# Two windowed-attention transformer layers with relative position bias, eight images

A Trainium2 kernel in raw Bass, and a series of changes to it. Each change is traced through the code, then its result is given.

Every engine runs the same schedule through run: iteration i walks twelve slots, and in each slot calls each of the engine's steps for images i - 2, i - 1, i and i + 1 at t = slot + 24, slot + 12, slot and slot - 12. The counter n runs over 16 image passes, eight per layer, and par = n % 2 picks one of two stack buffers. TensorE forms the projections, transposes and products in PSUM, ScalarE and VectorE copy them out and do the softmax, normalisation and Gelu work, and GpSimd handles biases and the padded keys of the 14-wide windows. FP32R operands are split into a high and a low half to keep precision. Each engine's queue is in order, and counted semaphores, such as s_tr at HEADS * n + h + 1, order the engines against each other.

## The inputs

The reference program's inputs, by name, type and shape:

~~~text
x: float32 [8, 16, 16, 192]
L0_conv_qkv_w: float32 [192, 576]
L0_conv_qkv_b: float32 [576]
L0_conv_proj_w: float32 [192, 192]
L0_conv_proj_b: float32 [192]
L0_conv_rel_pos_h: float32 [27, 16]
L0_conv_rel_pos_w: float32 [27, 16]
L0_conv_norm1_w: float32 [192]
L0_conv_norm1_b: float32 [192]
L0_conv_norm2_w: float32 [192]
L0_conv_norm2_b: float32 [192]
L0_conv_fc1_w: float32 [192, 768]
L0_conv_fc1_b: float32 [768]
L0_conv_fc2_w: float32 [768, 192]
L0_conv_fc2_b: float32 [192]
L1_conv_ln1_g: float32 [192]
L1_conv_ln1_b: float32 [192]
L1_conv_w_qkv: float32 [192, 576]
L1_conv_b_qkv: float32 [576]
L1_conv_w_proj: float32 [192, 192]
L1_conv_b_proj: float32 [192]
L1_conv_rel_pos_h: float32 [27, 16]
L1_conv_rel_pos_w: float32 [27, 16]
L1_conv_ln2_g: float32 [192]
L1_conv_ln2_b: float32 [192]
L1_conv_w_fc1: float32 [192, 768]
L1_conv_b_fc1: float32 [768]
L1_conv_w_fc2: float32 [768, 192]
L1_conv_b_fc2: float32 [192]
~~~

## The kernel

This version passes the check below. Parts that the changes do not touch are left out, as marked.

~~~python
from contextlib import ExitStack
import concourse.bass as bass
from concourse import mybir
F32 = mybir.dt.float32
F32R = mybir.dt.float32r
ALU = mybir.AluOpType
ACT = mybir.ActivationFunctionType
AX = mybir.AxisListType.X
P = 128
IMAGES, SIDE, D = 8, 16, 192
TOK = SIDE * SIDE
TILES = TOK // P
HEADS = 12
HD = D // HEADS
WS = 14
EDGE = SIDE - WS
MLP = 4 * D
MC = MLP // P
LO = D - P
QKV = 3 * D
WCOLS = 2 * D + 2 * P
GH = HEADS // 2
GF = GH * HD
GR = GH * WS
VW = HD + 1
NSEG = 3
NEG = -1.0e30
SETUP_DVE = 2 * 3
STACK_SETUP = 2 * (TILES + 1)
ZEROED = 2 + 2 + 2
COLS = 4 + 4 + MC + 2
V_LOADS = 16 * 2 * 3
W_LOADS = 16 * 2 * 5
STACK_ON_DVE = [h % 3 == 1 for h in range(HEADS)]
EPS = (1e-5, 1e-6)
R_QLO, R_RHI, R_RLO, R_MASK, R_MAX = 2 * HD, 3 * HD, 3 * HD + 2 * WS, 3 * HD + 4 * WS, 3 * HD + 4 * WS + 4
KROWS = 3 * HD
LAYER_IN = ["qkv_w", "qkv_b", "proj_w", "proj_b", "fc1_w", "fc2_w", "fc2_b"]
CONSTS = ["ident", "key_rows", "query_mask", "pad_mask", "head_mask"]
def build(nc, x, layers, const, out):
    x_t = x.rearrange("b h w d -> (b h w) d").rearrange("(t p) d -> p t d", p=P)
    out_t = out.rearrange("b h w d -> (b h w) d").rearrange("(t p) d -> p t d", p=P)
    with ExitStack() as ctx:
        def sb(name, shape, dt=F32):
            return ctx.enter_context(nc.sbuf_tensor(name, shape, dt))
        def sem(name):
            return ctx.enter_context(nc.semaphore(name))
        X = sb("X", [P, IMAGES * TILES, D])
# ... lines 49 to 57 left out
        w1_hi, w1_lo = sb("w1_hi", [P, 2, MLP], F32R), sb("w1_lo", [P, 2, MLP], F32R)
        wp, w2, qkvb, pb, b2, columns, n1, n2, b1, rel, rel_heads, kb, kb_blocks = ([] for _ in range(13))
        for L in range(2):
            wp.append(sb(f"wp{L}", [P, 2, D]))
            w2.append(sb(f"w2{L}", [P, MC, D]))
            qkvb.append(sb(f"qkvb{L}", [P, QKV]))
            pb.append(sb(f"pb{L}", [P, D]))
# ... lines 65 to 84 left out
        RW = 2 * HEADS * WS + HEADS
# ... lines 86 to 105 left out
        NP = 2
# ... lines 107 to 111 left out
        def bank(name):
            return ctx.enter_context(nc.psum_tensor(name, [P, 512], F32))
        FB = bank("front")
        TB, QB = bank("stack_transposes"), bank("by_query")
        KB = [bank(f"by_key{i}") for i in range(2)]
        VB = bank("times_v")
        BB = [bank(f"back{i}") for i in range(2)]
        def fc1_psum(m):
            return BB[(1, 0, 1)[m // 2]][:, (m % 2) * TOK:(m % 2 + 1) * TOK]
        s_x0, s_x, s_const = sem("x0_loaded"), sem("x_loaded"), sem("const_loaded")
# ... lines 122 to 160 left out
        def settle(eng, n):
            if not isinstance(n, int):
                eng.nop(nofuse=True)
        def x_slot(n0, n):
            return X[:, bass.ds((n - n0) * TILES, TILES), :] if not isinstance(n, int) \
                else X[:, (n - n0) * TILES:(n - n0 + 1) * TILES, :]
        def run(eng, *steps):
            def iteration(i, items):
                for slot in range(HEADS):
                    for step in steps:
                        for d in items:
                            n, L, par = i(d)
                            step(n, L, par, slot - HEADS * d)
            def static(i):
                items = [d for d in (-2, -1, 0, 1) if 0 <= i + d < 2 * IMAGES]
                iteration(lambda d: (i + d, (i + d) // IMAGES, (i + d) % 2), items)
            for i in range(-1, 3):
                static(i)
            for L in range(2):
                first = IMAGES * L + 3
                with eng.Fori(0, (IMAGES - 4) // 2, 1) as j:
                    for odd in range(2):
                        iteration(lambda d: (j * 2 + (first + odd + d), L, (first + odd + d) % 2), (-2, -1, 0, 1))
                for i in range(first + IMAGES - 4, first + IMAGES if L == 0 else 2 * IMAGES + 2):
                    static(i)
        def peeled(n):
            return isinstance(n, int)
        def from_second(n):
            return not peeled(n) or n >= 2
        block = ctx.enter_context(nc.Block())
        @block.sync
        def _(sp):
            def load_wqkv(L):
                w = layers[L]["qkv_w"]
                sp.dma_start(wqkv_in[:, 0, 0:QKV], w[0:P, :]).then_inc(s_wx, 16)
                sp.dma_start(wqkv_in[0:LO, 1, 0:QKV], w[P:D, :]).then_inc(s_wx, 16)
                sp.dma_start(wqkv_in[LO:P, 1, 0:QKV], w[P:D, :]).then_inc(s_wx, 16)
            def load_w1(L):
                w = layers[L]["fc1_w"]
                sp.dma_start(w1_in[:, 0, :], w[0:P, :]).then_inc(s_wy, 16)
                sp.dma_start(w1_in[0:LO, 1, :], w[P:D, :]).then_inc(s_wy, 16)
                sp.dma_start(w1_in[LO:P, 1, :], w[P:D, :]).then_inc(s_wy, 16)
            sp.dma_start(x_slot(0, 0), x_t[:, 0:TILES, :]).then_inc(s_x0, 16)
            load_wqkv(0)
            for name, tile in zip(CONSTS, (ident, key_rows, query_mask, pad_mask, head_mask)):
                sp.dma_start(tile[:], const[name]).then_inc(s_const, 16)
            for L in range(2):
                p = layers[L]
                sp.dma_start(qkvb[L][:, :], p["qkv_b"].unsqueeze(0).broadcast_to([P, QKV])).then_inc(s_vec, 16)
                sp.dma_start(rel[L][:, :, :], p["rel"]).then_inc(s_vec, 16)
                sp.dma_start(columns[L][:, :], p["columns"]).then_inc(s_vec, 16)
            sp.dma_start(X[:, TILES:, :], x_t[:, TILES:, :]).then_inc(s_x, 16)
            load_w1(0)
            for L in range(2):
                p = layers[L]
                for tile, name in ((pb[L], "proj_b"), (b2[L], "fc2_b")):
                    sp.dma_start(tile[:, :], p[name].unsqueeze(0).broadcast_to([P, D])).then_inc(s_w, 16)
                sp.dma_start(wp[L][:, 0, :], p["proj_w"][0:P, :]).then_inc(s_w, 16)
                sp.dma_start(wp[L][0:LO, 1, :], p["proj_w"][P:D, :]).then_inc(s_w, 16)
                sp.dma_start(w2[L][:, :, :], p["fc2_w"].rearrange("(m f) n -> f m n", f=P)).then_inc(s_w, 16)
            sp.wait_ge(s_wxl, 1)
            sp.wait_ge(s_wxh, 1)
            load_wqkv(1)
            def stack_neg_top(n, L, par, t):
                if t == 13:
                    sp.wait_ge(s_nto, n + 1)
                    settle(sp, n)
                    sp.wait_ge(s_s, HEADS * (n + 1))
                    settle(sp, n)
                    for part in range(2):
                        sp.dma_start(q_stack[par][R_MAX + part:R_MAX + part + 1, :, :].bitcast(F32),
                                     neg_top_t[part * HEADS:(part + 1) * HEADS, :].bitcast(F32)).then_inc(s_nd, 16)
            def store(n, L, par, t):
                if t == 35 and peeled(n) and n == 0:
                    sp.wait_ge(s_wyl, 1)
                    sp.wait_ge(s_wyh, 1)
                    load_w1(1)
                if t == 35 and L == 1:
                    sp.wait_ge(s_xm, n + 1)
                    settle(sp, n)
                    dst = out_t[:, bass.ds((n - IMAGES) * TILES, TILES), :] if not peeled(n) \
                        else out_t[:, (n - IMAGES) * TILES:(n - IMAGES + 1) * TILES, :]
                    sp.dma_start(dst, x_slot(IMAGES, n)).then_inc(s_out, 16)
            run(sp, stack_neg_top, store)
            sp.wait_ge(s_out, 16 * IMAGES)
        @block.gpsimd
        def _(pool):
# ... lines 248 to 253 left out
            def constant_rows(par):
                for a in range(TILES):
                    pool.tensor_copy(q_stack_tok[par][:, a, :, R_MASK:R_MASK + 4],
                                     query_mask[:, a, :].unsqueeze(1).broadcast_to([P, HEADS, 4])).then_inc(s_stack0, 1)
                pool.tensor_copy(k_stack[par][:, :, :],
                                 key_rows[:, :].unsqueeze(1).broadcast_to([P, HEADS, TOK])).then_inc(s_stack0, 1)
            def rstd(i, n):
                pool.wait_ge(n_var[i], n + 1)
                pool.wait_ge(n_hat[i], n)
                settle(pool, n)
                pool.tensor_tensor(norm_rstd[i][:, :], norm_var[i][:, :], minus_half[:, :],
                                   ALU.pow).then_inc(n_rstd[i], 1)
            def add_bias(L, n, bias, done):
                xs = x_slot(IMAGES * L, n)
                pool.tensor_tensor(xs, xs, bias[:, :].unsqueeze(1).broadcast_to([P, TILES, D]),
                                   ALU.add).then_inc(done, 1)
            def split_weights(L):
# ... lines 271 to 279 left out
            def split_w1(L):
                pool.wait_ge(s_wy, 48 * (L + 1))
                pool.wait_ge(s_f1, MC * IMAGES * L)
                pool.tensor_copy(w1_hi[:, :, :], w1_in[:, :, :]).then_inc(s_wyh, 1)
                pool.wait_ge(s_wyh, L + 1)
                pool.tensor_tensor(w1_lo[:, :, :], w1_in[:, :, :], w1_hi[:, :, :].bitcast(F32),
                                   ALU.subtract).then_inc(s_wyl, 1)
            def biases_and_pads(n, L, par, t):
                if t == -11 and peeled(n) and n < 2:
                    constant_rows(n)
                if t == -12 and peeled(n) and n == IMAGES:
                    split_weights(1)
                if t == 24 and peeled(n) and n == IMAGES:
                    split_w1(1)
                if t == 0:
                    pool.wait_ge(n_hat[0], n + 1)
                    pool.wait_ge(s_w, W_LOADS)
                    settle(pool, n)
                    add_bias(L, n, pb[L], s_xb)
                if t == 1:
                    pool.wait_ge(s_pmax, n + 1)
                    pool.wait_ge(s_psum, n)
                    settle(pool, n)
                    for a in range(TILES):
                        src = rel_tok[:, a, 0:2 * HEADS * WS].rearrange("p (h k) -> p h k", k=WS)
                        dst = pad_e[:, a * 2 * HEADS:(a + 1) * 2 * HEADS, :]
                        for s, (lo, hi) in enumerate(((0, EDGE), (EDGE, WS))):
                            m = seg_max[s][:, a, :, :].rearrange("p w h -> p (w h)").unsqueeze(2)
                            last = pool.tensor_tensor(dst[:, :, lo:hi], src[:, :, lo:hi],
                                                      m.broadcast_to([P, 2 * HEADS, hi - lo]), ALU.subtract)
                    last.then_inc(s_psub, 1)
                if t == 2:
                    pool.wait_ge(s_qkvo, 3 * (n + 1))
                    if from_second(n):
                        pool.wait_ge(s_av, HEADS * (n - 1))
                    settle(pool, n)
                    pool.tensor_copy(v_ones[par][:, :, :, 0:HD],
                                     v_new[:, :, :].rearrange("p a (h c) -> p a h c", c=HD)).then_inc(s_v, 1)
                if t == 4:
                    pool.wait_ge(s_psum, n + 1)
                    pool.wait_ge(s_wsub, n)
                    pool.wait_ge(s_wmul, n)
                    settle(pool, n)
                    for seg, (hs, ws) in enumerate(((0, 1), (1, 1), (1, 0))):
                        pool.tensor_tensor(pad_max[:, seg, :, :], seg_max[hs][:, :, 0, :], seg_max[ws][:, :, 1, :],
                                           ALU.add)
                        last = pool.tensor_tensor(pad_prod[:, seg, :, :], seg_sum[hs][:, :, 0, :],
                                                  seg_sum[ws][:, :, 1, :], ALU.mult)
                    last.then_inc(s_pcomb, 1)
                if t == 5:
                    pool.wait_ge(s_pcomb, n + 1)
                    settle(pool, n)
                    flat = pad_max[:, :, :, :].rearrange("p s a h -> p s (a h)")
                    pool.tensor_tensor(flat, flat, pad_mask[:, :, :], ALU.add).then_inc(s_pmask, 1)
                    pool.wait_ge(s_pmask, n + 1)
                    settle(pool, n)
                    pool.tensor_tensor(pad_max[:, :, :, :], pad_max[:, :, :, :],
                                       rel_tok[:, :, 2 * HEADS * WS:RW].unsqueeze(1).broadcast_to(
                                           [P, NSEG, TILES, HEADS]), ALU.add).then_inc(s_pqb, 1)
# ... lines 339 to 375 left out
            def roots(n, L, par, t):
                if t == -12:
                    rstd(0, n)
                if t == 29:
                    rstd(1, n)
            run(pool, biases_and_pads, roots)
        @block.scalar
        def _(act):
            act.wait_ge(s_wxs, 1)
            act.wait_ge(s_zero, ZEROED)
            act.activation(wqkv_hi[:, :, :], wqkv_in[:, :, :], ACT.Copy).then_inc(s_wxh, 1)
            def affine(i, n, L, bank):
                act.wait_ge(n_tr[i], n + 1)
                act.wait_ge(n_hi[i], n)
                act.wait_ge(n_lo[i], n)
                act.wait_ge(s_vec, V_LOADS)
                norm = (n1, n2)[i][L]
                for c in range(2):
                    last = act.activation(xn[i][:, c, :], bank[:, c * TOK:(c + 1) * TOK], ACT.Identity,
                                          bias=norm[:, c, 1:2], scale=norm[:, c, 0:1])
                last.then_inc(n_aff[i], 1)
            def exps(n, L, par, t):
                h = t - 14
                if 0 <= h < HEADS:
                    act.wait_ge(s_st, HEADS * n + h + 1)
                    if not (peeled(n) and n == 0) or h >= NP:
                        act.wait_ge(s_av, HEADS * n + h - NP + 1)
                    act.activation(probs[h % NP][:, :, :], KB[h % 2][:, :].rearrange("p (k t) -> p k t", k=2),
                                   ACT.Exp).then_inc(s_ex, 1)
            def chain(n, L, par, t):
                if t == -10:
                    affine(0, n, L, FB)
                if t == -5:
                    act.wait_ge(s_qt, n + 1)
                    act.wait_ge(s_rel, 2 * n)
                    act.wait_ge(s_rt, TILES * n)
                    act.activation(q_t[:, :, :], FB[0:GF, :].rearrange("p (g t) -> p g t", g=2),
                                   ACT.Copy).then_inc(s_qto, 1)
                if t in (-4, -3):
                    w = t + 4
                    act.wait_ge(s_rel, 2 * n + w + 1)
                    act.wait_ge(s_rt, TILES * n)
                    act.activation(rel_t[:, w, :, :].rearrange("p g (r c) -> p g r c", c=SIDE),
                                   FB[0:GR, :].rearrange("p (g r c) -> p g r c" if w == 0 else "p (g c r) -> p g r c",
                                                         g=2, r=SIDE), ACT.Copy).then_inc(s_relo, 1)
                if t in (-2, -1):
                    a = t + 2
                    if a == 0:
                        act.wait_ge(s_pqb, n)
                        act.wait_ge(s_rlo, TILES * n)
                        act.wait_ge(s_psub, n)
                    act.wait_ge(s_rt, TILES * n + a + 1)
                    act.activation(rel_tok[:, a, 0:4 * GR].rearrange("p (x h k) -> p x h k", h=GH, k=WS),
                                   FB[:, 0:4 * GR].rearrange("p (x k h) -> p x h k", h=GH, k=WS), ACT.Copy)
                    act.activation(rel_tok[:, a, 4 * GR:RW], FB[:, 4 * GR:RW], ACT.Copy).then_inc(s_rto, 1)
                if t == 2:
                    act.wait_ge(s_psub, n + 1)
                    act.activation(pad_e[:, :, :], pad_e[:, :, :], ACT.Exp).then_inc(s_pexp, 1)
                if t == 14:
                    act.wait_ge(s_wsub, n + 1)
                    act.activation(pad_w[:, :, :], pad_w[:, :, :], ACT.Exp).then_inc(s_wexp, 1)
                if t == 3 and peeled(n) and n == 0:
                    act.wait_ge(s_wy, 48)
                    act.activation(w1_hi[:, :, :], w1_in[:, :, :], ACT.Copy).then_inc(s_wyh, 1)
                if t == 28:
                    act.wait_ge(s_at, n + 1)
                    act.wait_ge(s_pr, n)
                    act.activation(att_t[:, 0, :], BB[0][:, 0:TOK], ACT.Copy)
                    act.activation(att_t[0:LO, 1, :], BB[0][0:LO, TOK:2 * TOK], ACT.Copy).then_inc(s_ato, 1)
                if t == 31:
                    affine(1, n, L, BB[0])
                if t == 33:
                    for m in range(MC):
                        act.wait_ge(s_f1, MC * n + 2 * (m // 2) + 2)
                        act.wait_ge(s_f2, TILES * n)
                        act.activation(hid[:, m, :], fc1_psum(m), ACT.Gelu,
                                       bias=b1[L][:, m:m + 1]).then_inc(s_ge, 1)
            def stacks(n, L, par, t):
                if 0 <= t < HEADS and not STACK_ON_DVE[t]:
                    h = t
                    act.wait_ge(s_tr, HEADS * n + h + 1)
                    act.wait_ge(s_stack0, STACK_SETUP)
                    if from_second(n):
                        act.wait_ge(s_st, HEADS * (n - 2) + h + 1)
                    act.activation(q_stack[par][:, h, :], TB[:, 0:TOK], ACT.Copy)
                    act.activation(k_stack[par][0:KROWS, h, :], TB[0:KROWS, TOK:2 * TOK],
                                   ACT.Copy).then_inc(s_sta, 1)
                if t == 13:
                    act.wait_ge(s_nt, n + 1)
                    act.wait_ge(s_nd, 32 * n)
                    act.activation(neg_top_t[:, :], BB[1][0:2 * HEADS, 0:TOK], ACT.Copy).then_inc(s_nto, 1)
            run(act, exps, chain, stacks)
        @block.vector
        def _(dve):
            for par in range(2):
                dve.memset(q_stack_tok[par][:, :, :, :].bitcast(F32), 0.0).then_inc(s_zero, 1)
            dve.wait_ge(s_wx, 48)
            dve.tensor_scalar(wqkv_in[:, :, D:2 * D], wqkv_in[:, :, D:2 * D], HD ** -0.5, None,
                              ALU.mult).then_inc(s_wxs, 1)
            def setup_vectors():
                dve.wait_ge(s_vec, V_LOADS)
# ... lines 477 to 507 left out
            def norm_hat(i, n, L):
# ... lines 509 to 517 left out
                last.then_inc(n_hat[i], 1)
            def split_norm(i, n):
                dve.wait_ge(n_aff[i], n + 1)
                dve.wait_ge(s_qkv if i == 0 else s_f1, (3 if i == 0 else MC) * n)
                dve.tensor_copy(xn_hi[i][:, :, :], xn[i][:, :, :]).then_inc(n_hi[i], 1)
                dve.wait_ge(n_hi[i], n + 1)
                dve.tensor_tensor(xn_lo[i][:, :], xn[i][:, 0, :], xn_hi[i][:, 0, :].bitcast(F32), ALU.subtract)
                dve.tensor_tensor(xn_hi[i][LO:P, 1, :], xn[i][LO:P, 1, :], xn_hi[i][LO:P, 1, :].bitcast(F32),
                                  ALU.subtract).then_inc(n_lo[i], 1)
            def split_rel(n, par, a):
                dve.wait_ge(s_rto, TILES * n + a + 1)
                rows = q_stack_tok[par][:, a, :, R_RHI:R_RLO].rearrange("p h (w k) -> p w h k", w=2)
                low = q_stack_tok[par][:, a, :, R_RLO:R_MASK].rearrange("p h (w k) -> p w h k", w=2)
                src = rel_tok[:, a, 0:2 * HEADS * WS].rearrange("p (w h k) -> p w h k", w=2, k=WS)
                dve.tensor_copy(rows, src).then_inc(s_rhi, 1)
                dve.wait_ge(s_rhi, TILES * n + a + 1)
                dve.tensor_tensor(low, src, rows.bitcast(F32), ALU.subtract).then_inc(s_rlo, 1)
            def chain(n, L, par, t):
# ... lines 536 to 539 left out
                if t in (-8, -7):
# ... lines 541 to 543 left out
                    if a == 0:
                        dve.wait_ge(s_qkh, n)
                        dve.wait_ge(s_qkl, n)
                        dve.wait_ge(s_qt, n)
                    dve.tensor_tensor(qk[:, a, :], FB[:, 0:2 * D], qkvb[L][:, 0:2 * D], ALU.add).then_inc(s_qkvo, 1)
                if t == -6:
                    dve.wait_ge(s_qkv, 3 * (n + 1))
                    dve.wait_ge(s_v, n)
                    dve.tensor_tensor(v_new[:, :, :],
                                      FB[:, :].rearrange("p (a f) -> p a f", a=TILES)[:, :, 0:D],
                                      qkvb[L][:, 2 * D:QKV].unsqueeze(1).broadcast_to([P, TILES, D]),
                                      ALU.add).then_inc(s_qkvo, 1)
# ... lines 556 to 559 left out
                    for a in range(TILES):
                        dve.tensor_copy(
                            q_stack_tok[par][:, a, :, 0:2 * HD].rearrange("p h (t c) -> p h t c", t=2),
                            qk[:, a, 0:D].rearrange("p (h c) -> p h c", c=HD).unsqueeze(2)
                            .broadcast_to([P, HEADS, 2, HD]))
                    k_in = qk[:, :, D:2 * D].rearrange("p a (h c) -> p a h c", c=HD)
                    for at in (0, 2 * HD):
                        last = dve.tensor_copy(k_stack_tok[par][:, :, :, at:at + HD], k_in)
                    last.then_inc(s_qkh, 1)
                if t == -5:
                    dve.wait_ge(s_qkh, n + 1)
                    dve.tensor_tensor(
                        q_stack_tok[par][:, :, :, R_QLO:R_QLO + HD],
                        qk[:, :, 0:D].rearrange("p a (h c) -> p a h c", c=HD),
                        q_stack_tok[par][:, :, :, 0:HD].bitcast(F32), ALU.subtract)
                    dve.tensor_tensor(
                        k_stack_tok[par][:, :, :, HD:2 * HD],
                        qk[:, :, D:2 * D].rearrange("p a (h c) -> p a h c", c=HD),
                        k_stack_tok[par][:, :, :, 0:HD].bitcast(F32), ALU.subtract).then_inc(s_qkl, 1)
                if t == -1:
                    split_rel(n, par, 0)
                if t == 0:
                    dve.wait_ge(s_rto, TILES * (n + 1))
                    dve.wait_ge(s_psub, n)
                    dve.wait_ge(s_pcomb, n)
                    rows = rel_tok[:, :, 0:2 * HEADS * WS].rearrange("p a (h k) -> p a h k", k=WS)
                    for s, (lo, hi) in enumerate(((0, EDGE), (EDGE, WS))):
                        last = dve.tensor_reduce(seg_max[s][:, :, :, :].rearrange("p a w h -> p a (w h)"),
                                                 rows[:, :, :, lo:hi], AX, ALU.max)
                    last.then_inc(s_pmax, 1)
                if t == 3:
                    dve.wait_ge(s_pexp, n + 1)
                    dve.wait_ge(s_pcomb, n)
                    for s, (lo, hi) in enumerate(((0, EDGE), (EDGE, WS))):
                        last = dve.tensor_reduce(
                            seg_sum[s][:, :, :, :].rearrange("p a w h -> p (a w h)"), pad_e[:, :, lo:hi], AX, ALU.add)
                    last.then_inc(s_psum, 1)
                if t == 7:
                    dve.wait_ge(s_pqb, n + 1)
                    dve.wait_ge(s_top, n)
                    dve.tensor_reduce(pad_top[:, :], pad_max[:, :, :, :].rearrange("p s a h -> p (a h) s"), AX,
                                      ALU.max).then_inc(s_ptop, 1)
                if t == 27:
                    dve.wait_ge(s_av, HEADS * (n + 1))
                    dve.wait_ge(s_padout, n + 1)
                    dve.wait_ge(s_padsum, n + 1)
                    dve.wait_ge(s_at, n)
                    dve.wait_ge(s_att, n)
                    o = VB[:, :].rearrange("p (a t) -> p a t", a=TILES)[:, :, 0:HEADS * VW] \
                        .rearrange("p a (h c) -> p a h c", c=VW)
                    a4 = att[:, :, :].rearrange("p a (h c) -> p a h c", c=HD)
                    dve.tensor_tensor(a4, o[:, :, :, 0:HD], pad_out[:, :, :, :], ALU.add)
# ... lines 612 to 617 left out
                if t == 29:
                    xs = x_slot(IMAGES * L, n)
                    dve.wait_ge(s_pr, n + 1)
                    dve.wait_ge(s_xb, n + 1)
                    dve.tensor_tensor(xs, xs, BB[1][:, 0:TILES * D].rearrange("p (a d) -> p a d", d=D),
                                      ALU.add).then_inc(s_xa, 1)
                    dve.wait_ge(s_xa, n + 1)
                    norm_stats(1, n, L)
                if t == 30:
                    norm_hat(1, n, L)
            def row_maxima(n, L, par, t):
                if 0 <= t < HEADS and STACK_ON_DVE[t]:
                    dve.wait_ge(s_tr, HEADS * n + t + 1)
                    dve.wait_ge(s_stack0, STACK_SETUP)
# ... lines 632 to 642 left out
            def chain_end(n, L, par, t):
                if t == -12:
                    if peeled(n) and n == 0:
                        dve.wait_ge(s_x0, 16)
                    else:
                        dve.wait_ge(s_x, 16)
                    if L == 1:
                        dve.wait_ge(s_xm, n - IMAGES + 1)
                    norm_stats(0, n, L)
                if t == -10:
                    split_norm(0, n)
                    if peeled(n) and n == 0:
                        dve.wait_ge(s_wxh, 1)
                        dve.tensor_tensor(wqkv_lo[:, :, :], wqkv_in[:, :, :], wqkv_hi[:, :, :].bitcast(F32),
                                          ALU.subtract).then_inc(s_wxl, 1)
                if t == -1:
                    split_rel(n, par, 1)
                if t == 12:
                    dve.wait_ge(s_smax, HEADS * (n + 1))
                    dve.wait_ge(s_ptop, n + 1)
                    dve.wait_ge(s_nlo, n)
                    dve.wait_ge(s_wsub, n)
                    dve.tensor_tensor(top[:, :, :], row_max[:, :, :].rearrange("p h a -> p a h"),
                                      pad_top[:, :].rearrange("p (a h) -> p a h", a=TILES), ALU.max).then_inc(s_top, 1)
                    dve.wait_ge(s_top, n + 1)
                    dve.wait_ge(s_nt, n)
                    dve.tensor_scalar(neg_top[:, :, 0, :], top[:, :, :], -1.0, None, ALU.mult).then_inc(s_nhi, 1)
                    dve.wait_ge(s_nhi, n + 1)
                    dve.scalar_tensor_tensor(neg_top[:, :, 1, :], top[:, :, :], -1.0, neg_top[:, :, 0, :].bitcast(F32),
                                             ALU.mult, ALU.subtract).then_inc(s_nlo, 1)
                if t == 4 and peeled(n) and n == 0:
                    dve.wait_ge(s_wyh, 1)
                    dve.tensor_tensor(w1_lo[:, :, :], w1_in[:, :, :], w1_hi[:, :, :].bitcast(F32),
                                      ALU.subtract).then_inc(s_wyl, 1)
                if t == 31:
                    split_norm(1, n)
                if t == 35:
                    xs = x_slot(IMAGES * L, n)
                    dve.wait_ge(s_f2, TILES * (n + 1))
                    dve.wait_ge(s_xb2, n + 1)
                    dve.tensor_tensor(xs, xs, BB[0][:, 0:TILES * D].rearrange("p (a d) -> p a d", d=D),
                                      ALU.add).then_inc(s_xm, 1)
            run(dve, chain, row_maxima, chain_end)
        @block.tensor
        def _(pe):
            def split_product(psum, chunks):
                for i, (lhs, rhs) in enumerate(chunks):
                    last = pe.matmul(psum, lhs, rhs, start=(i == 0), stop=(i == len(chunks) - 1))
                return last
            def norm_transposes(i, n, bank):
                pe.wait_ge(n_hat[i], n + 1)
                for c in range(2):
                    for a in range(TILES):
                        last = pe.transpose(bank[:, c * TOK + a * P:c * TOK + (a + 1) * P],
                                            xhat[i][:, a, c * P:(c + 1) * P], ident[:, :])
                last.then_inc(n_tr[i], 1)
            def xn_times(psum, a, cols):
                tok = slice(a * P, (a + 1) * P)
                return split_product(psum, [
                    (xn_hi[0][:, 0, tok], wqkv_hi[:, 0, cols]), (xn_hi[0][:, 0, tok], wqkv_lo[:, 0, cols]),
                    (xn_lo[0][:, tok], wqkv_hi[:, 0, cols]),
                    (xn_hi[0][:, 1, tok], wqkv_hi[:, 1, cols]), (xn_hi[0][:, 1, tok], wqkv_lo[:, 1, cols])])
            def front(n, L, par, t):
                if t == -11:
                    pe.wait_ge(s_rto, TILES * n)
                    pe.wait_ge(s_const, 16 * len(CONSTS))
                    norm_transposes(0, n, FB)
                if t in (-9, -8):
                    a = t + 9
                    if a == 0:
                        pe.wait_ge(n_lo[0], n + 1)
                        pe.wait_ge(s_wxl, L + 1)
                        pe.wait_ge(n_aff[0], n + 1)
                    else:
                        pe.wait_ge(s_qkvo, 3 * n + 1)
                    xn_times(FB[:, 0:2 * D], a, slice(0, 2 * D)).then_inc(s_qkv, 1)
                if t == -7:
                    pe.wait_ge(s_qkvo, 3 * n + 2)
# ... lines 721 to 730 left out
                if t in (-5, -4):
# ... lines 732 to 735 left out
                    else:
                        pe.wait_ge(s_relo, 2 * n + 1)
                    grid = q_t[:, :, :].rearrange("p g (r c) -> p g r c" if w == 0 else "p g (r c) -> p g c r", c=SIDE)
                    dst = FB[0:GR, :].rearrange("p (g r c) -> p g r c", g=2, c=SIDE)
                    for i in range(WS):
                        at = slice(i, i + WS + 1, WS) if i < EDGE else slice(i, i + 1)
                        last = pe.matmul(dst[:, :, at, :], rel_heads[L][:, w, WS - 1 - i:2 * WS - 1 - i, :]
                                         .rearrange("p k h -> p (k h)"), grid[:, :, at, :], start=True, stop=True)
                    last.then_inc(s_rel, 1)
                if t in (-3, -2):
                    a = t + 3
                    if a == 0:
                        pe.wait_ge(s_relo, 2 * (n + 1))
                    else:
                        pe.wait_ge(s_rto, TILES * n + 1)
# ... lines 751 to 755 left out
                    for g in range(2):
                        col = 4 * GR + g * GH
                        last = pe.matmul(FB[:, col:col + GH], q_t[:, g, a * P:(a + 1) * P],
                                         kb_blocks[L][:, g, :], start=True, stop=True)
                    last.then_inc(s_rt, 1)
            def scores_by_key(n, L, par, t):
                h = t - 14
                if 0 <= h < HEADS:
# ... lines 764 to 770 left out
                    last.then_inc(s_st, 1)
            def times_v(n, L, par, t):
                h = t - 15
                if 0 <= h < HEADS:
# ... lines 775 to 784 left out
            def evacuated(n, h):
                by_dve = sum(STACK_ON_DVE[:h + 1])
                if STACK_ON_DVE[h]:
                    pe.wait_ge(s_std, sum(STACK_ON_DVE) * n + by_dve)
                else:
                    pe.wait_ge(s_sta, (HEADS - sum(STACK_ON_DVE)) * n + h + 1 - by_dve)
            def stacks(n, L, par, t):
                h = t - 1
                if 0 <= h < HEADS:
                    evacuated(n, h)
                    if not (peeled(n) and n == 0 and h == 0):
                        pe.wait_ge(s_smax, HEADS * n + h)
                    for a in range(TILES):
                        last = pe.matmul(QB[:, a * TOK:(a + 1) * TOK], q_stack[par][:, h, a * P:(a + 1) * P],
                                         k_stack[par][:, h, :], start=True, stop=True)
                    last.then_inc(s_s, 1)
            def transposes(n, L, par, t):
                h = t
                if 0 <= h < HEADS:
                    if h == 0:
# ... lines 805 to 811 left out
                        elif n == 1:
                            evacuated(0, HEADS - 1)
                    else:
                        evacuated(n, h - 1)
                    for a in range(TILES):
                        pe.transpose(TB[:, a * P:(a + 1) * P], q_stack_tok[par][:, a, h, :].bitcast(F32), ident[:, :])
                    settle(pe, n)
                    for a in range(TILES):
                        last = pe.transpose(TB[0:KROWS, TOK + a * P:TOK + (a + 1) * P],
                                            k_stack_tok[par][:, a, h, :].bitcast(F32), ident[:, :])
                    last.then_inc(s_tr, 1)
                if t == 13:
                    pe.wait_ge(s_nlo, n + 1)
                    pe.wait_ge(s_nhi, n + 1)
                    if from_second(n):
                        pe.wait_ge(s_ge, MC * (n - 1))
                    for a in range(TILES):
                        last = pe.transpose(BB[1][0:2 * HEADS, a * P:(a + 1) * P],
                                            neg_top[:, a, :, :].rearrange("p t h -> p (t h)").bitcast(F32), ident[:, :])
                    last.then_inc(s_nt, 1)
            def fc1(n, L, m):
                f = slice(m * P, (m + 1) * P)
                split_product(fc1_psum(m), [
                    (w1_hi[:, 0, f], xn_hi[1][:, 0, :]), (w1_lo[:, 0, f], xn_hi[1][:, 0, :]),
                    (w1_hi[:, 0, f], xn_lo[1][:, :]),
                    (w1_hi[:, 1, f], xn_hi[1][:, 1, :]), (w1_lo[:, 1, f], xn_hi[1][:, 1, :])]).then_inc(s_f1, 1)
            def back(n, L, par, t):
                if t == 27:
                    pe.wait_ge(s_att, n + 1)
                    pe.wait_ge(s_xm, n)
                    for a in range(TILES):
                        pe.transpose(BB[0][:, a * P:(a + 1) * P], att[:, a, 0:P], ident[:, :])
                        last = pe.transpose(BB[0][0:LO, TOK + a * P:TOK + (a + 1) * P], att[:, a, P:D], ident[:, :])
                    last.then_inc(s_at, 1)
                if t == 28:
                    pe.wait_ge(s_ato, n + 1)
                    pe.wait_ge(s_w, W_LOADS)
                    pe.wait_ge(s_nto, min(n + 2, 2 * IMAGES) if peeled(n) else n + 2)
                    for a in range(TILES):
                        last = split_product(BB[1][:, a * D:(a + 1) * D], [
                            (att_t[:, 0, a * P:(a + 1) * P], wp[L][:, 0, :]),
                            (att_t[0:LO, 1, a * P:(a + 1) * P], wp[L][0:LO, 1, :])])
                    last.then_inc(s_pr, 1)
                if t == 30:
                    pe.wait_ge(s_ato, n + 1)
                    norm_transposes(1, n, BB[0])
                if t == 32:
                    pe.wait_ge(n_lo[1], n + 1)
# ... lines 860 to 864 left out
                if t == 33:
                    pe.wait_ge(s_ge, MC * n + 2)
                    for m in range(4, MC):
                        fc1(n, L, m)
                if t in (34, 35):
                    a = t - 34
                    for m in range(MC):
                        if a == 0:
                            pe.wait_ge(s_ge, MC * n + max(m + 1, 4))
                        last = pe.matmul(BB[0][:, a * D:(a + 1) * D], hid[:, m, a * P:(a + 1) * P], w2[L][:, m, :],
                                         start=(m == 0), stop=(m == MC - 1))
                    last.then_inc(s_f2, 1)
            run(pe, scores_by_key, stacks, transposes, times_v, back, front)
def kernel(**inputs):
    import numpy as np
    import concourse.bacc as bacc
    from concourse.bass_utils import run_bass_kernel_spmd
    nc = bacc.Bacc("TRN2", target_bir_lowering=False, num_devices=1)
    arrays = {}
    def dram(name, a):
        a = np.ascontiguousarray(a)
        arrays[name] = a
        return nc.dram_tensor(name, a.shape, mybir.dt.from_np(a.dtype), kind="ExternalInput").ap()
    names = [dict(qkv_w="L0_conv_qkv_w", qkv_b="L0_conv_qkv_b", proj_w="L0_conv_proj_w", proj_b="L0_conv_proj_b",
                  rel_h="L0_conv_rel_pos_h", rel_w="L0_conv_rel_pos_w", n1_w="L0_conv_norm1_w",
                  n1_b="L0_conv_norm1_b", n2_w="L0_conv_norm2_w", n2_b="L0_conv_norm2_b", fc1_w="L0_conv_fc1_w",
                  fc1_b="L0_conv_fc1_b", fc2_w="L0_conv_fc2_w", fc2_b="L0_conv_fc2_b"),
             dict(qkv_w="L1_conv_w_qkv", qkv_b="L1_conv_b_qkv", proj_w="L1_conv_w_proj", proj_b="L1_conv_b_proj",
                  rel_h="L1_conv_rel_pos_h", rel_w="L1_conv_rel_pos_w", n1_w="L1_conv_ln1_g", n1_b="L1_conv_ln1_b",
                  n2_w="L1_conv_ln2_g", n2_b="L1_conv_ln2_b", fc1_w="L1_conv_w_fc1", fc1_b="L1_conv_b_fc1",
                  fc2_w="L1_conv_w_fc2", fc2_b="L1_conv_b_fc2")]
    x = dram("in_x", inputs["x"])
    layers = []
    for L, of in enumerate(names):
        layer = {k: dram(f"in_{k}_{L}", inputs[of[k]]) for k in LAYER_IN}
        columns = np.zeros((P, COLS), np.float32)
        for at, name in enumerate(("n1_w", "n1_b", "n2_w", "n2_b")):
            v, at = np.asarray(inputs[of[name]]), at + 2 * (at // 2)
            columns[:, at] = v[:P]
            columns[:, at + 2] = np.tile(v[P:], 2)
        columns[:, 8:8 + MC] = np.asarray(inputs[of["fc1_b"]]).reshape(MC, P).T
        columns[:GF, 8 + MC:] = np.asarray(inputs[of["qkv_b"]])[D:2 * D].reshape(2, GF).T
        layer["columns"] = dram(f"in_columns_{L}", columns)
        rels = [np.tile(np.asarray(inputs[of[r]])[::-1].T, (GH, 1)) for r in ("rel_h", "rel_w")]
        layer["rel"] = dram(f"in_rel_{L}", np.stack(rels, axis=1))
        layers.append(layer)
    r, c = np.divmod(np.arange(TOK), SIDE)
    window = 2 * (r >= WS) + (c >= WS)
    rows = np.zeros((P, TOK), np.float32)
    t = np.arange(TOK)
    for at in (R_RHI, R_RLO):
        rows[at + r % WS, t] = 1
        rows[at + WS + c % WS, t] = 1
    rows[R_MASK + window, t] = 1
    rows[R_MAX:R_MAX + 2] = 1
    w_tile = window.reshape(TILES, P).T
    q_mask = np.where(w_tile[:, :, None] == np.arange(4), 0, NEG).astype(np.float32)
    in_seg = np.stack([np.isin(w_tile, s) for s in ((1, 3), (1, 2, 3), (2, 3))], axis=1)
    p_mask = np.repeat(np.where(in_seg, 0, NEG)[:, :, :, None], HEADS, axis=3).reshape(P, NSEG, -1).astype(np.float32)
    h_mask = (np.arange(GF)[:, None] // HD == np.arange(GH)).astype(np.float32)
    const = {k: dram("c_" + k, a) for k, a in zip(CONSTS, (np.eye(P, dtype=np.float32), rows, q_mask, p_mask, h_mask))}
    out = nc.dram_tensor("out", (IMAGES, SIDE, SIDE, D), F32, kind="ExternalOutput").ap()
    build(nc, x, layers, const, out)
    r = run_bass_kernel_spmd(nc, [arrays], core_ids=[0])
    return r.results[0]["out"]
~~~

## The check

Each version is built for the chip and then run in the instruction-level simulator with its race detector on. The run must end, and the outputs must be finite and agree with the reference within bounds. A version can fail by a data race (a PSUM bank conflict among them), a semaphore race, a deadlock, NaN or inf, wrong values, a read of memory that it has not written, or a refusal by the build. The simulator fills memory that was never written with NaN and refuses most reads of bytes that still belong to an earlier tile.

## Change 1, to the kernel above

This one passes the check and is taken as given; a later change starts from it.

~~~diff
--- before.py
+++ after.py
@@ -315,7 +315,7 @@
                     settle(pool, n)
                     pool.tensor_copy(v_ones[par][:, :, :, 0:HD],
                                      v_new[:, :, :].rearrange("p a (h c) -> p a h c", c=HD)).then_inc(s_v, 1)
-                if t == 4:
+                if t == 9:
                     pool.wait_ge(s_psum, n + 1)
                     pool.wait_ge(s_wsub, n)
                     pool.wait_ge(s_wmul, n)
@@ -326,7 +326,6 @@
                         last = pool.tensor_tensor(pad_prod[:, seg, :, :], seg_sum[hs][:, :, 0, :],
                                                   seg_sum[ws][:, :, 1, :], ALU.mult)
                     last.then_inc(s_pcomb, 1)
-                if t == 5:
                     pool.wait_ge(s_pcomb, n + 1)
                     settle(pool, n)
                     flat = pad_max[:, :, :, :].rearrange("p s a h -> p s (a h)")
@@ -402,6 +401,12 @@
                         act.wait_ge(s_av, HEADS * n + h - NP + 1)
                     act.activation(probs[h % NP][:, :, :], KB[h % 2][:, :].rearrange("p (k t) -> p k t", k=2),
                                    ACT.Exp).then_inc(s_ex, 1)
+            def rel_out(w, n):
+                act.wait_ge(s_rel, 2 * n + w + 1)
+                act.wait_ge(s_rt, TILES * n)
+                act.activation(rel_t[:, w, :, :].rearrange("p g (r c) -> p g r c", c=SIDE),
+                               FB[0:GR, :].rearrange("p (g r c) -> p g r c" if w == 0 else "p (g c r) -> p g r c",
+                                                     g=2, r=SIDE), ACT.Copy).then_inc(s_relo, 1)
             def chain(n, L, par, t):
                 if t == -10:
                     affine(0, n, L, FB)
~~~

## Change 2, to the kernel above

~~~diff
--- before.py
+++ after.py
@@ -31,7 +31,7 @@
 COLS = 4 + 4 + MC + 2
 V_LOADS = 16 * 2 * 3
 W_LOADS = 16 * 2 * 5
-STACK_ON_DVE = [h % 3 == 1 for h in range(HEADS)]
+STACK_ON_DVE = [h in (9, 10) for h in range(HEADS)]
 EPS = (1e-5, 1e-6)
 R_QLO, R_RHI, R_RLO, R_MASK, R_MAX = 2 * HD, 3 * HD, 3 * HD + 2 * WS, 3 * HD + 4 * WS, 3 * HD + 4 * WS + 4
 KROWS = 3 * HD
@@ -296,7 +296,7 @@
                     pool.wait_ge(s_w, W_LOADS)
                     settle(pool, n)
                     add_bias(L, n, pb[L], s_xb)
-                if t == 1:
+                if t == 5:
                     pool.wait_ge(s_pmax, n + 1)
                     pool.wait_ge(s_psum, n)
                     settle(pool, n)
@@ -315,7 +315,7 @@
                     settle(pool, n)
                     pool.tensor_copy(v_ones[par][:, :, :, 0:HD],
                                      v_new[:, :, :].rearrange("p a (h c) -> p a h c", c=HD)).then_inc(s_v, 1)
-                if t == 4:
+                if t == 9:
                     pool.wait_ge(s_psum, n + 1)
                     pool.wait_ge(s_wsub, n)
                     pool.wait_ge(s_wmul, n)
@@ -326,7 +326,6 @@
                         last = pool.tensor_tensor(pad_prod[:, seg, :, :], seg_sum[hs][:, :, 0, :],
                                                   seg_sum[ws][:, :, 1, :], ALU.mult)
                     last.then_inc(s_pcomb, 1)
-                if t == 5:
                     pool.wait_ge(s_pcomb, n + 1)
                     settle(pool, n)
                     flat = pad_max[:, :, :, :].rearrange("p s a h -> p s (a h)")
@@ -428,7 +427,7 @@
                     act.activation(rel_tok[:, a, 0:4 * GR].rearrange("p (x h k) -> p x h k", h=GH, k=WS),
                                    FB[:, 0:4 * GR].rearrange("p (x k h) -> p x h k", h=GH, k=WS), ACT.Copy)
                     act.activation(rel_tok[:, a, 4 * GR:RW], FB[:, 4 * GR:RW], ACT.Copy).then_inc(s_rto, 1)
-                if t == 2:
+                if t == 6:
                     act.wait_ge(s_psub, n + 1)
                     act.activation(pad_e[:, :, :], pad_e[:, :, :], ACT.Exp).then_inc(s_pexp, 1)
                 if t == 14:
@@ -444,12 +443,6 @@
                     act.activation(att_t[0:LO, 1, :], BB[0][0:LO, TOK:2 * TOK], ACT.Copy).then_inc(s_ato, 1)
                 if t == 31:
                     affine(1, n, L, BB[0])
-                if t == 33:
-                    for m in range(MC):
-                        act.wait_ge(s_f1, MC * n + 2 * (m // 2) + 2)
-                        act.wait_ge(s_f2, TILES * n)
-                        act.activation(hid[:, m, :], fc1_psum(m), ACT.Gelu,
-                                       bias=b1[L][:, m:m + 1]).then_inc(s_ge, 1)
             def stacks(n, L, par, t):
                 if 0 <= t < HEADS and not STACK_ON_DVE[t]:
                     h = t
@@ -464,7 +457,14 @@
                     act.wait_ge(s_nt, n + 1)
                     act.wait_ge(s_nd, 32 * n)
                     act.activation(neg_top_t[:, :], BB[1][0:2 * HEADS, 0:TOK], ACT.Copy).then_inc(s_nto, 1)
-            run(act, exps, chain, stacks)
+            def gelus(n, L, par, t):
+                if t == 33:
+                    for m in range(MC):
+                        act.wait_ge(s_f1, MC * n + 2 * (m // 2) + 2)
+                        act.wait_ge(s_f2, TILES * n)
+                        act.activation(hid[:, m, :], fc1_psum(m), ACT.Gelu,
+                                       bias=b1[L][:, m:m + 1]).then_inc(s_ge, 1)
+            run(act, exps, chain, stacks, gelus)
         @block.vector
         def _(dve):
             for par in range(2):
@@ -566,7 +566,7 @@
                     for at in (0, 2 * HD):
                         last = dve.tensor_copy(k_stack_tok[par][:, :, :, at:at + HD], k_in)
                     last.then_inc(s_qkh, 1)
-                if t == -5:
+                if t == -4:
                     dve.wait_ge(s_qkh, n + 1)
                     dve.tensor_tensor(
                         q_stack_tok[par][:, :, :, R_QLO:R_QLO + HD],
~~~

The change leaves only heads 9 and 10 to VectorE's stack copies, and issues GpSimd's pad steps, ScalarE's pad_e Exp and gelus, and VectorE's low-half subtractions later. Two things are to be checked: whether the low halves in q_stack_tok and k_stack_tok are written before their transposes, and whether ScalarE can reach t == 6 while VectorE waits on s_pexp at t == 3.

The subtractions still wait on `s_qkh` and still carry one `s_qkl` per image; they now stand at t == -4, ahead of `split_rel` at t == -1 in the same queue. A wait for `s_qkl` at n + 1 counts the same writes.

For image 0, VectorE's `chain` in slot 3 stops at `dve.wait_ge(s_pexp, n + 1)`, and slot 3's `row_maxima` is queued behind it. `s_pexp` comes from ScalarE's t == 6. Before slot 6 ScalarE's `stacks` must copy heads 0 to 5, all of them now ScalarE's. Head 4, in slot 4, waits for `s_tr` at 5.

TensorE issues head 4's transposes in slot 4 after its own `stacks` for head 3, which waits for `s_smax` at 3. A head's maxima follow its scores, issued in slot h + 1, so VectorE's slots up to 2 cover heads 0 and 1 and the count is 2. The third maximum sits behind VectorE's wait on `s_pexp`. VectorE waits for ScalarE, ScalarE for TensorE, TensorE for VectorE, and GpSimd's t == 9 waits for the `s_psum` that VectorE never issues.

Verdict: it deadlocks.

Result: the version deadlocked.

~~~text
DeadlockException: Deadlock detected!
simulate(): machine quiescent with 27 timeline(s) still parked — deadlock:
  core 0 I-1067: parked on SemWait { wait: SyncWait { sync_type: semaphore, id: 155, ant_name: Some("stacks_transposed"), wait_mode: sem_ge_imm, wait_value: Some(5), wait_reg: None }, receive_overhead_ns: 4 }
  core 0 I-259: parked on SemWait { wait: SyncWait { sync_type: semaphore, id: 150, ant_name: Some("pad_segment_sum"), wait_mode: sem_ge_imm, wait_value: Some(1), wait_reg: None }, receive_overhead_ns: 8 }
  core 0 I-3173: parked on SemWait { wait: SyncWait { sync_type: semaphore, id: 149, ant_name: Some("pad_exp"), wait_mode: sem_ge_imm, wait_value: Some(1), wait_reg: None }, receive_overhead_ns: 11 }
[cut]
~~~

## Change 3, on top of change 1

~~~diff
--- before.py
+++ after.py
@@ -31,7 +31,7 @@
 COLS = 4 + 4 + MC + 2
 V_LOADS = 16 * 2 * 3
 W_LOADS = 16 * 2 * 5
-STACK_ON_DVE = [h % 3 == 1 for h in range(HEADS)]
+STACK_ON_DVE = [h in (9, 10) for h in range(HEADS)]
 EPS = (1e-5, 1e-6)
 R_QLO, R_RHI, R_RLO, R_MASK, R_MAX = 2 * HD, 3 * HD, 3 * HD + 2 * WS, 3 * HD + 4 * WS, 3 * HD + 4 * WS + 4
 KROWS = 3 * HD
@@ -296,7 +296,7 @@
                     pool.wait_ge(s_w, W_LOADS)
                     settle(pool, n)
                     add_bias(L, n, pb[L], s_xb)
-                if t == 1:
+                if t == 5:
                     pool.wait_ge(s_pmax, n + 1)
                     pool.wait_ge(s_psum, n)
                     settle(pool, n)
@@ -447,14 +447,6 @@
                     act.wait_ge(s_pr, n)
                     act.activation(att_t[:, 0, :], BB[0][:, 0:TOK], ACT.Copy)
                     act.activation(att_t[0:LO, 1, :], BB[0][0:LO, TOK:2 * TOK], ACT.Copy).then_inc(s_ato, 1)
-                if t == 31:
-                    affine(1, n, L, BB[0])
-                if t == 33:
-                    for m in range(MC):
-                        act.wait_ge(s_f1, MC * n + 2 * (m // 2) + 2)
-                        act.wait_ge(s_f2, TILES * n)
-                        act.activation(hid[:, m, :], fc1_psum(m), ACT.Gelu,
-                                       bias=b1[L][:, m:m + 1]).then_inc(s_ge, 1)
             def stacks(n, L, par, t):
                 if 0 <= t < HEADS and not STACK_ON_DVE[t]:
                     h = t
@@ -465,11 +457,24 @@
                     act.activation(q_stack[par][:, h, :], TB[:, 0:TOK], ACT.Copy)
                     act.activation(k_stack[par][0:KROWS, h, :], TB[0:KROWS, TOK:2 * TOK],
                                    ACT.Copy).then_inc(s_sta, 1)
+            def neg_top_out(n, L, par, t):
                 if t == 13:
                     act.wait_ge(s_nt, n + 1)
                     act.wait_ge(s_nd, 32 * n)
                     act.activation(neg_top_t[:, :], BB[1][0:2 * HEADS, 0:TOK], ACT.Copy).then_inc(s_nto, 1)
-            run(act, exps, chain, stacks)
+            def chain_end(n, L, par, t):
+                if t == -4:
+                    rel_out(1, n)
+                if t == 30:
+                    affine(1, n, L, BB[0])
+            def gelus(n, L, par, t):
+                if t == 32:
+                    for m in range(MC):
+                        act.wait_ge(s_f1, MC * n + 2 * (m // 2) + 2)
+                        act.wait_ge(s_f2, TILES * n)
+                        act.activation(hid[:, m, :], fc1_psum(m), ACT.Gelu,
+                                       bias=b1[L][:, m:m + 1]).then_inc(s_ge, 1)
+            run(act, neg_top_out, exps, chain, stacks, chain_end, gelus)
         @block.vector
         def _(dve):
             for par in range(2):
@@ -592,18 +597,20 @@
                         last = dve.tensor_reduce(seg_max[s][:, :, :, :].rearrange("p a w h -> p a (w h)"),
                                                  rows[:, :, :, lo:hi], AX, ALU.max)
                     last.then_inc(s_pmax, 1)
-                if t == 3:
+                if t == 8:
                     dve.wait_ge(s_pexp, n + 1)
                     dve.wait_ge(s_pcomb, n)
                     for s, (lo, hi) in enumerate(((0, EDGE), (EDGE, WS))):
                         last = dve.tensor_reduce(
                             seg_sum[s][:, :, :, :].rearrange("p a w h -> p (a w h)"), pad_e[:, :, lo:hi], AX, ALU.add)
                     last.then_inc(s_psum, 1)
-                if t == 7:
+                if t == 10:
                     dve.wait_ge(s_pqb, n + 1)
                     dve.wait_ge(s_top, n)
                     dve.tensor_reduce(pad_top[:, :], pad_max[:, :, :, :].rearrange("p s a h -> p (a h) s"), AX,
                                       ALU.max).then_inc(s_ptop, 1)
+                if t == 31:
+                    split_norm(1, n)
                 if t == 27:
                     dve.wait_ge(s_av, HEADS * (n + 1))
                     dve.wait_ge(s_padout, n + 1)
@@ -679,15 +686,14 @@
                     dve.wait_ge(s_wyh, 1)
                     dve.tensor_tensor(w1_lo[:, :, :], w1_in[:, :, :], w1_hi[:, :, :].bitcast(F32),
                                       ALU.subtract).then_inc(s_wyl, 1)
-                if t == 31:
-                    split_norm(1, n)
+            def finish(n, L, par, t):
                 if t == 35:
                     xs = x_slot(IMAGES * L, n)
                     dve.wait_ge(s_f2, TILES * (n + 1))
                     dve.wait_ge(s_xb2, n + 1)
                     dve.tensor_tensor(xs, xs, BB[0][:, 0:TILES * D].rearrange("p (a d) -> p a d", d=D),
                                       ALU.add).then_inc(s_xm, 1)
-            run(dve, chain, row_maxima, chain_end)
+            run(dve, chain, row_maxima, chain_end, finish)
         @block.tensor
         def _(pe):
             def split_product(psum, chunks):
@@ -825,6 +831,7 @@
                         last = pe.transpose(TB[0:KROWS, TOK + a * P:TOK + (a + 1) * P],
                                             k_stack_tok[par][:, a, h, :].bitcast(F32), ident[:, :])
                     last.then_inc(s_tr, 1)
+            def first(n, L, par, t):
                 if t == 13:
                     pe.wait_ge(s_nlo, n + 1)
                     pe.wait_ge(s_nhi, n + 1)
~~~

The change reassigns stack heads, retimes the pad, affine, split_norm and gelu steps, and splits step functions on ScalarE, VectorE and TensorE, adding a rel_out call and a function first. Two things are to be checked: whether s_relo advances exactly twice per image, as its waits assume, and whether TensorE issues the neg_top transposes so that s_nt reaches the count neg_top_out awaits.

ScalarE's `chain` keeps `if t in (-4, -3):` with w = t + 4: it copies w = 0 in slot 8 and w = 1 in slot 9, one `s_relo` each. `chain_end` adds `rel_out(1, n)` at t == -4, also slot 8. Image 0 thus writes `rel_t` for w = 0, 1 and 1, and `s_relo` rises three times against the assumed two. The third copy waits only for `s_rel` at 2 and `s_rt` at 0, both met by the second copy. ScalarE does not await the second copy's completion, so two writes of the same bytes race.

A chip can suffer too. The second increment satisfies TensorE's `pe.wait_ge(s_relo, 2 * (n + 1))`, so it may rewrite `FB` while the third copy reads it, which the Trainium skill's PSUM page calls a bank collision with wrong data.

The transposes that carry `s_nt` now sit in `first`, absent from `run(pe, scores_by_key, stacks, transposes, times_v, back, front)`. `neg_top_out` would wait forever, a second fault. It comes later: t == 13 of image 0 lies in iteration 1, the repeated write in iteration -1.

Verdict: it fails with a data race.

Result: the version failed with a data race.

~~~text
RaceCondition: Single-core race (core 0)
WRITE(rel_t) without proper synchronization with prior op WRITE(rel_t) which is Activation instruction #6, but this WRITE is only synchronized with Activation instructions through #5.
Prior Instruction I-1032 : ACT Activation wait:S[rel_transposed]>=0 out=[dt.float32@rel_t_set+512:[[1024, 84], [1, 512]]] in=[dt.float32@front_set:[[512, 84], [256, 2], [1, 16], [16, 16]], 0, 1, 0] func=ActivationFunctionType.Copy  update:S[rel_t_ready]++1
Current Instruction I-1035 : ACT Activation wait:S[rel_transposed]>=0 out=[dt.float32@rel_t_set+512:[[1024, 84], [1, 512]]] in=[dt.float32@front_set:[[512, 84], [256, 2], [1, 16], [16, 16]], 0, 1, 0] func=ActivationFunctionType.Copy  update:S[rel_t_ready]++1
~~~

## Change 4, to the kernel above

~~~diff
--- before.py
+++ after.py
@@ -31,7 +31,7 @@
 COLS = 4 + 4 + MC + 2
 V_LOADS = 16 * 2 * 3
 W_LOADS = 16 * 2 * 5
-STACK_ON_DVE = [h % 3 == 1 for h in range(HEADS)]
+STACK_ON_DVE = [h in (9, 10) for h in range(HEADS)]
 EPS = (1e-5, 1e-6)
 R_QLO, R_RHI, R_RLO, R_MASK, R_MAX = 2 * HD, 3 * HD, 3 * HD + 2 * WS, 3 * HD + 4 * WS, 3 * HD + 4 * WS + 4
 KROWS = 3 * HD
@@ -296,7 +296,7 @@
                     pool.wait_ge(s_w, W_LOADS)
                     settle(pool, n)
                     add_bias(L, n, pb[L], s_xb)
-                if t == 1:
+                if t == 5:
                     pool.wait_ge(s_pmax, n + 1)
                     pool.wait_ge(s_psum, n)
                     settle(pool, n)
@@ -315,7 +315,7 @@
                     settle(pool, n)
                     pool.tensor_copy(v_ones[par][:, :, :, 0:HD],
                                      v_new[:, :, :].rearrange("p a (h c) -> p a h c", c=HD)).then_inc(s_v, 1)
-                if t == 4:
+                if t == 9:
                     pool.wait_ge(s_psum, n + 1)
                     pool.wait_ge(s_wsub, n)
                     pool.wait_ge(s_wmul, n)
@@ -326,7 +326,6 @@
                         last = pool.tensor_tensor(pad_prod[:, seg, :, :], seg_sum[hs][:, :, 0, :],
                                                   seg_sum[ws][:, :, 1, :], ALU.mult)
                     last.then_inc(s_pcomb, 1)
-                if t == 5:
                     pool.wait_ge(s_pcomb, n + 1)
                     settle(pool, n)
                     flat = pad_max[:, :, :, :].rearrange("p s a h -> p s (a h)")
@@ -428,7 +427,7 @@
                     act.activation(rel_tok[:, a, 0:4 * GR].rearrange("p (x h k) -> p x h k", h=GH, k=WS),
                                    FB[:, 0:4 * GR].rearrange("p (x k h) -> p x h k", h=GH, k=WS), ACT.Copy)
                     act.activation(rel_tok[:, a, 4 * GR:RW], FB[:, 4 * GR:RW], ACT.Copy).then_inc(s_rto, 1)
-                if t == 2:
+                if t == 6:
                     act.wait_ge(s_psub, n + 1)
                     act.activation(pad_e[:, :, :], pad_e[:, :, :], ACT.Exp).then_inc(s_pexp, 1)
                 if t == 14:
@@ -444,12 +443,6 @@
                     act.activation(att_t[0:LO, 1, :], BB[0][0:LO, TOK:2 * TOK], ACT.Copy).then_inc(s_ato, 1)
                 if t == 31:
                     affine(1, n, L, BB[0])
-                if t == 33:
-                    for m in range(MC):
-                        act.wait_ge(s_f1, MC * n + 2 * (m // 2) + 2)
-                        act.wait_ge(s_f2, TILES * n)
-                        act.activation(hid[:, m, :], fc1_psum(m), ACT.Gelu,
-                                       bias=b1[L][:, m:m + 1]).then_inc(s_ge, 1)
             def stacks(n, L, par, t):
                 if 0 <= t < HEADS and not STACK_ON_DVE[t]:
                     h = t
@@ -464,7 +457,14 @@
                     act.wait_ge(s_nt, n + 1)
                     act.wait_ge(s_nd, 32 * n)
                     act.activation(neg_top_t[:, :], BB[1][0:2 * HEADS, 0:TOK], ACT.Copy).then_inc(s_nto, 1)
-            run(act, exps, chain, stacks)
+            def gelus(n, L, par, t):
+                if t == 33:
+                    for m in range(MC):
+                        act.wait_ge(s_f1, MC * n + 2 * (m // 2) + 2)
+                        act.wait_ge(s_f2, TILES * n)
+                        act.activation(hid[:, m, :], fc1_psum(m), ACT.Gelu,
+                                       bias=b1[L][:, m:m + 1]).then_inc(s_ge, 1)
+            run(act, exps, chain, stacks, gelus)
         @block.vector
         def _(dve):
             for par in range(2):
@@ -566,7 +566,7 @@
                     for at in (0, 2 * HD):
                         last = dve.tensor_copy(k_stack_tok[par][:, :, :, at:at + HD], k_in)
                     last.then_inc(s_qkh, 1)
-                if t == -5:
+                if t == -4:
                     dve.wait_ge(s_qkh, n + 1)
                     dve.tensor_tensor(
                         q_stack_tok[par][:, :, :, R_QLO:R_QLO + HD],
@@ -576,9 +576,7 @@
                         k_stack_tok[par][:, :, :, HD:2 * HD],
                         qk[:, :, D:2 * D].rearrange("p a (h c) -> p a h c", c=HD),
                         k_stack_tok[par][:, :, :, 0:HD].bitcast(F32), ALU.subtract).then_inc(s_qkl, 1)
-                if t == -1:
-                    split_rel(n, par, 0)
-                if t == 0:
+                if t == 4:
                     dve.wait_ge(s_rto, TILES * (n + 1))
                     dve.wait_ge(s_psub, n)
                     dve.wait_ge(s_pcomb, n)
@@ -587,14 +585,14 @@
                         last = dve.tensor_reduce(seg_max[s][:, :, :, :].rearrange("p a w h -> p a (w h)"),
                                                  rows[:, :, :, lo:hi], AX, ALU.max)
                     last.then_inc(s_pmax, 1)
-                if t == 3:
+                if t == 8:
                     dve.wait_ge(s_pexp, n + 1)
                     dve.wait_ge(s_pcomb, n)
                     for s, (lo, hi) in enumerate(((0, EDGE), (EDGE, WS))):
                         last = dve.tensor_reduce(
                             seg_sum[s][:, :, :, :].rearrange("p a w h -> p (a w h)"), pad_e[:, :, lo:hi], AX, ALU.add)
                     last.then_inc(s_psum, 1)
-                if t == 7:
+                if t == 10:
                     dve.wait_ge(s_pqb, n + 1)
                     dve.wait_ge(s_top, n)
                     dve.tensor_reduce(pad_top[:, :], pad_max[:, :, :, :].rearrange("p s a h -> p (a h) s"), AX,
@@ -655,8 +653,8 @@
                         dve.wait_ge(s_wxh, 1)
                         dve.tensor_tensor(wqkv_lo[:, :, :], wqkv_in[:, :, :], wqkv_hi[:, :, :].bitcast(F32),
                                           ALU.subtract).then_inc(s_wxl, 1)
-                if t == -1:
-                    split_rel(n, par, 1)
+                if t in (-2, -1):
+                    split_rel(n, par, t + 2)
                 if t == 12:
                     dve.wait_ge(s_smax, HEADS * (n + 1))
                     dve.wait_ge(s_ptop, n + 1)
@@ -874,7 +872,7 @@
                         last = pe.matmul(BB[0][:, a * D:(a + 1) * D], hid[:, m, a * P:(a + 1) * P], w2[L][:, m, :],
                                          start=(m == 0), stop=(m == MC - 1))
                     last.then_inc(s_f2, 1)
-            run(pe, scores_by_key, stacks, transposes, times_v, back, front)
+            run(pe, scores_by_key, stacks, transposes, times_v, front, back)
 def kernel(**inputs):
     import numpy as np
     import concourse.bacc as bacc
~~~

The change gives VectorE stack heads 9 and 10 only, issues the pad chain, gelus and low-half subtractions later and the first split_rel earlier, and runs front before back. Two things are to be checked: whether each wait on s_pmax, s_psub, s_pexp, s_psum and s_pqb can be met in the new slots, and whether front's waits never need work queued behind back.

For image i the pad chain is VectorE's `s_pmax` in slot 4, GpSimd's `s_psub` in 5, ScalarE's `s_pexp` in 6, VectorE's `s_psum` in 8 and GpSimd's `s_pqb` in 9. VectorE awaits `s_pqb` in slot 10, as does ScalarE at t == -2 of image i + 1. Each wait names a lower slot. ScalarE reaches slot 6 after copying heads 0 to 5. Head 5 needs TensorE's slot 5, whose `stacks` asks for `s_smax` at 12n + 4. VectorE stops for `s_pexp` only in slot 8, with `row_maxima` of slots 0 to 7 ahead of it.

`front` serves image i + 1, `back` image i - 2. `front` in slot 5 needs `s_qkvo` from VectorE's slot 5, behind a wait on `s_pr`; `back` issued that in slot 4. In slot 7 it needs the `q_t` copy, which stands behind `affine(1, n, L, BB[0])` in ScalarE's `chain`; `back` issued those transposes in slot 6. `front` in slot 9 needs `s_relo` from ScalarE's `chain`. `gelus`, which needs slot 9's `back` for `s_f1`, now follows `chain` and `stacks`, so that copy is not behind it. The `s_rto` copy of slot 10 is behind `gelus`, but `front` in slot 10 follows `back` of slot 9.

Verdict: it passes the check.

Result: the version passed the check.

## Change 5, on top of change 4

~~~diff
--- before.py
+++ after.py
@@ -566,7 +566,7 @@
                     for at in (0, 2 * HD):
                         last = dve.tensor_copy(k_stack_tok[par][:, :, :, at:at + HD], k_in)
                     last.then_inc(s_qkh, 1)
-                if t == -4:
+                if t == -5:
                     dve.wait_ge(s_qkh, n + 1)
                     dve.tensor_tensor(
                         q_stack_tok[par][:, :, :, R_QLO:R_QLO + HD],
~~~

The change moves VectorE's subtractions that form the low halves in q_stack_tok and k_stack_tok from t == -4 to t == -5. Two things are to be checked: whether the high halves are written and counted on s_qkh before the subtractions read them, and whether the transposes of image n - 2 have finished reading the same par buffers before the low halves are overwritten.

VectorE's `chain` copies the high halves in the block printed above the subtractions: two copies into `q_stack_tok`, one per tile, then two into `k_stack_tok`, at columns 0 and 2 * HD. The last carries `s_qkh`. The subtractions read columns 0:HD of both buffers, which the earlier copies of this group wrote, and `dve.wait_ge(s_qkh, n + 1)` still stands before them. One increment per image against n + 1 means the current image's group has completed.

Images n and n - 2 share par. Image n - 2 is transposed at t = 0 to 11 in iteration n - 2. The subtractions for image n now stand in slot 7 of iteration n - 1. One slot earlier, at t == -6, the same queue holds `dve.wait_ge(s_qkv, 3 * (n + 1))`. That count needs TensorE's QKV products for image n, issued in iteration n - 1 behind all those transposes. The Trainium skill's page TensorE: Matmul & The Clock Gate states that matmuls complete in program order and that a transpose is a matmul. The old rows are therefore read before slot 7 overwrites them.

Verdict: it passes the check.

Result: the version passed the check.

## Change 6, on top of change 4

~~~diff
--- before.py
+++ after.py
@@ -31,7 +31,7 @@
 COLS = 4 + 4 + MC + 2
 V_LOADS = 16 * 2 * 3
 W_LOADS = 16 * 2 * 5
-STACK_ON_DVE = [h in (9, 10) for h in range(HEADS)]
+STACK_ON_DVE = [h % 3 == 1 for h in range(HEADS)]
 EPS = (1e-5, 1e-6)
 R_QLO, R_RHI, R_RLO, R_MASK, R_MAX = 2 * HD, 3 * HD, 3 * HD + 2 * WS, 3 * HD + 4 * WS, 3 * HD + 4 * WS + 4
 KROWS = 3 * HD
~~~

The change sets STACK_ON_DVE so that VectorE copies heads 1, 4, 7 and 10 out of TB and ScalarE copies the other eight. Two things are to be checked: whether the s_std and s_sta counts awaited in evacuated match the copies each engine issues, and whether VectorE reaches its copies without its waits on s_pexp and s_pqb closing a cycle through TensorE and ScalarE.

The list is now true for heads 1, 4, 7 and 10, so `sum(STACK_ON_DVE)` is 4. ScalarE's `stacks` skips these and adds one `s_sta` for each of the other eight. `evacuated` derives its counts from the same list: head 9 asks for `s_sta` at 8n + 7, matching heads 0, 2, 3, 5, 6, 8 and 9; head 10 asks for `s_std` at 4n + 4; head 11 asks for `s_sta` at 8n + 8. VectorE's copy has the guard `STACK_ON_DVE[t]`, four heads per image.

VectorE waits on `s_pexp` in slot 8, behind its copies of heads 1, 4 and 7. ScalarE issues `s_pexp` in slot 6, after copying heads 0, 2, 3 and 5; head 5's transposes wait for head 4, copied in VectorE's slot 4. `s_psub` comes from GpSimd's slot 5 and needs `s_pmax` from VectorE's slot 4. Head 7 in slot 7 needs head 6 from ScalarE's slot 6. In slot 10 VectorE awaits `s_pqb` before copying head 10; GpSimd issues it in slot 9 from the `s_psum` of slot 8. Each of these waits points to a lower slot, so no cycle forms.

Verdict: it passes the check.

Result: the version passed the check.
